# A change to a kernel

A Trainium2 kernel in raw Bass. Each change is traced through the code before it is run; then its result is given, and at the end why.

## The inputs

From the reference program:

~~~python
kernel_name = 'mk_hybrid_d1_jaxref_r8_65fd55'
~~~

The reference program's inputs, by name, type and shape:

~~~text
L0_attn_a_x: float32 [4, 1024, 128]
L0_attn_a_conv_w: float32 [128, 1, 4]
L0_attn_a_conv_b: float32 [128]
L0_attn_a_qk_w: float32 [256, 128]
L0_attn_a_v_w: float32 [256, 128]
L0_attn_a_g_w: float32 [256, 128]
L0_attn_a_g_b: float32 [256]
L0_attn_a_o_w: float32 [128, 256]
L0_attn_a_ln_g: float32 [128]
L0_attn_a_ln_b: float32 [128]
L0_attn_a_freqs: float32 [16, 16]
L0_attn_a_gamma: float32 [16, 1, 1]
L0_attn_b_Wq: float32 [128, 128]
L0_attn_b_Wk: float32 [128, 128]
L0_attn_b_Wv: float32 [128, 128]
L0_attn_b_Wo: float32 [128, 128]
L0_ffn_wqkv: float32 [2, 128, 1536]
L0_ffn_q_scale: float32 [2, 64]
L0_ffn_k_scale: float32 [2, 64]
L0_ffn_wo: float32 [2, 512, 128]
L0_ffn_ln_g: float32 [2, 128]
L0_ffn_ln_b: float32 [2, 128]
L0_ffn_w1: float32 [2, 128, 682]
L0_ffn_b1: float32 [2, 682]
L0_ffn_w2: float32 [2, 341, 128]
L0_ffn_b2: float32 [2, 128]
~~~

## The kernel

This version passes the check below. Parts that the changes do not touch are left out, as marked.

~~~python
import math
from contextlib import ExitStack
import concourse.bass as bass
from concourse import mybir
P = 128
NB, T = 4, 1024
NT = T // P
# ... lines 8 to 13 stand in the diff
AX_X = mybir.AxisListType.X
DEPTH = 2
NH, DH = 8, 64
INNER = NH * DH
NPAIR = NH // 2
WIN = 64
WK = P + WIN
HID_DIM = P * 4 * 2 // 3
NHC = 3
HC = -(-HID_DIM // NHC)
# ... lines 24 to 28 left out
CT = 2
TABLES = 1 + 10 * CT + 1
# ... lines 31 to 38 stand in the diff
MAX_SPLIT = 4
TURN_SLOT = 5
class Count:
    def __init__(self, sem, per, credit=0):
        self.sem, self.per, self.credit = sem, per, credit
    def at(self, g, k):
        return g * self.per + (self.credit + k)
def allocators(nc, ctx, prefix):
    def sb(name, shape, dt=F32):
        return ctx.enter_context(nc.sbuf_tensor(prefix + name, shape, dt))
    def ps(name, shape, dt=F32):
        return ctx.enter_context(nc.psum_tensor(prefix + name, shape, dt))
    def sem(name):
        return nc.alloc_semaphore(prefix + name)
    return sb, ps, sem
class Norm:
    def __init__(self, sem, keep, chunks, banks, dst, rs, sq):
        self.keep, self.chunks, self.banks = keep, chunks, banks
        self.dst, self.rs, self.sq = dst, rs, sq
# ... lines 58 to 105 left out
def ffn_stage(nc, d, keep, stage):
    X, ident, identb = keep["X"], keep["ident"], keep["identb"]
    with nc.cleanup_on_exit(), ExitStack() as ctx:
        sb, ps, sem = allocators(nc, ctx, f"ffn{stage}_")
# ... lines 110 to 116 left out
        COLS = sb("COLS", [P, DEPTH, 3])
        QS = sb("QS", [P, DEPTH, 2, DH])
# ... lines 119 to 127 left out
        QK = sb("QK", [P, 2, 2, NPAIR, P])
# ... lines 129 to 132 left out
        NM = sb("NM", [P, 2, 2, NPAIR])
        DEN = sb("DEN", [P, 2, 2, NPAIR])
        RDEN = sb("RDEN", [P, 2, 2, NPAIR])
        PB = sb("PB", [P, 2, 2, NPAIR, P])
        PT = sb("PT", [P, 2, NPAIR, P])
        OT = sb("OT", [P, 2, NPAIR, NB, P])
        H2, SQ2, RS, HN = (sb(name, [P, NB * P]) for name in ("H2", "SQ2", "RS", "HN"))
        G = sb("G", [HC, NHC, NB * P])
        AG = sb("AG", [HC, NHC, NB * P])
        w0_ps, w1_ps, s_ps, m_ps = (ps(n, [P, 2, 512]) for n in ("w0", "w1", "s", "m"))
        nsq, nrs = [SQ2, H2], [RS, HN]
        s_set, s_qkv, s_qkv1, s_mlp_w, s_wo, s_w2, s_bias, s_folded, s_w1, s_rope, s_rope1, s_scaled, s_zero = (
# ... lines 145 to 153 left out
        scores, negmax, probs, rden, normed = (
            sem(n) for n in ("scores", "negmax", "probs", "rden", "normed"))
# ... lines 156 to 740 left out
def attn_a_stage(nc, d, keep):
    X, ident = keep["X"], keep["ident"]
    with nc.cleanup_on_exit(), ExitStack() as ctx:
        sb, ps, sem = allocators(nc, ctx, "attn_a_")
        XIN = sb("XIN", [P, NB, T])
        XN = sb("XN", [P, NB, PAD + T])
# ... lines 747 to 762 left out
        OUT = sb("OUT", [P, 2, CT, T])
# ... lines 764 to 767 left out
        XC = XIN
# ... lines 769 to 771 left out
        s_gamma, s_pos, s_ident, s_shared, s_w = (sem(n) for n in ("gamma", "pos", "ident", "shared", "w"))
        s_x = [sem(f"x{b}") for b in range(NB)]
        s_set, s_gp, s_tab, s_turns, s_trig, s_sin = (sem(n) for n in ("set", "gp", "tab", "turns", "trig", "sin"))
# ... lines 775 to 1071 left out
        def _(dve):
# ... lines 1073 to 1160 left out
            for w in WINDOWS:
                if w < NU:
# ... lines 1163 to 1172 left out
                    dve.tensor_tensor(A[:, :], cos[:, c, :], Q[:, PAD - 1:PAD - 1 + T], ALU.add).then_inc(kcos, 1)
# ... lines 1174 to 1185 left out
                if w < NU:
                    dve.wait_ge(avg, n + 1)
                    dve.wait_ge(s_ratio, c + 1)
                    dve.tensor_tensor_scan(M[:, :], rdecay[:, c, :], A[:, :], 0.0, ALU.mult, ALU.add).then_inc(summed, 1)
# ... lines 1190 to 1196 left out
def wait(eng, sem, value):
    if not isinstance(value, int) or value > 0:
        eng.wait_ge(sem, value)
def attn_b_stage(nc, d, keep):
    X = keep["X"]
    with nc.cleanup_on_exit(), ExitStack() as ctx:
        sb, ps, sem = allocators(nc, ctx, "attn_b_")
        XN = sb("XN", [P, NB, T])
        XE = sb("XE", [P, T])
# ... lines 1206 to 1231 stand in the diff
        NCH = NB * T // 512
        s_wq, s_wk, s_w, s_set, vq_set = sem("wq"), sem("wk"), sem("w"), sem("set"), sem("vq_set")
        n_centred, n_squared, n_var, n_ln, n_rstd, n_out = (sem("n_centred"), sem("n_squared"), sem("n_var"), sem("n_ln"),
# ... lines 1235 to 1241 stand in the diff
        s_load = [sem(f"load{i}") for i in range(RING)]
        s_rows = [sem(f"rows{i}") for i in range(2)]
        s_back = [[sem(f"back{half}_{i}") for i in range(2)] for half in range(2)]
        s1_mm, s1_read, maxima, parts = sem("s1_mm"), sem("s1_read"), sem("maxima"), sem("parts")
        s2_mm, probs, pv, vq = sem("s2_mm"), sem("probs"), sem("pv"), sem("vq")
# ... lines 1247 to 1282 stand in the diff
                if n == final_step(b):
# ... lines 1284 to 1293 stand in the diff
            return TA[:, w, :], TB[:, w, :]
        def rows_of(n, g):
# ... lines 1296 to 1303 stand in the diff
            for w, (s, names) in enumerate(((s_wq, ("WqT", "WqpT")), (s_wk, ("WkT", "WkpT")))):
                for i in range(2):
# ... lines 1306 to 1342 stand in the diff
                if b >= 2:
                    sp.wait_ge(s1_mm, s1_at["out", b - 2, half] + 1)
# ... lines 1345 to 1347 left out
                cols = slice(half * 512, (half + 1) * 512)
                for g in range(BG):
                    sp.dma_start(DA[rows_of(n, g), b % 2, cols], OS[32 * g + BD:32 * g + 2 * BD, n % 2, cols])\
                      .then_inc(s_back[half][n % 2], 16)
                if (n, half) != (NG - 1, 1):
                    for g in range(BG):
                        sp.dma_start(OA[rows_of(n, g), b % 2, cols], OS[32 * g:32 * g + BD, n % 2, cols])\
# ... lines 1355 to 1362 stand in the diff
            for w in range(2):
                store_parts(0, w)
            for m in range(1, RING):
# ... lines 1366 to 1369 left out
            for n in range(NG):
# ... lines 1371 to 1379 left out
                if n + RING < NG:
                    sp.wait_ge(s2_mm, last_exp(n, NT - 1) + 1)
# ... lines 1382 to 1388 left out
        def _(pe):
# ... lines 1390 to 1414 left out
            def value_product(b):
# ... lines 1416 to 1418 left out
                for t in range(NT):
                    last = pe.matmul(o_ps[t // 4][:, t % 4 * P:(t % 4 + 1) * P], XN[:, b, t * P:(t + 1) * P], Wv[:, :],
                                     start=True, stop=True)
                last.then_inc(v_mm, 1)
# ... lines 1423 to 1448 left out
            for c in range(4, 8):
                w, h = divmod(c - 4, 2)
                if c >= 6:
                    centre(c)
                for i in range(2):
# ... lines 1454 to 1505 stand in the diff
                if (n, j) == (0, 0):
                    pe.wait_ge(v_copied, 2 * NB)
# ... lines 1508 to 1517 stand in the diff
                                     stop=(j == 4 * half + 3), skip_group_check=True)
                last.then_inc(pv, 1)
            def output_unit(b, half):
                k = s1_at["out", b, half]
                wait(pe, s1_read, k - 1)
                pe.wait_ge(s_scaled, 2 * b + half + 1)
                pe.matmul(s1_ps[k % 2][:, :], Wo[:, :], OA[:, b % 2, half * 512:(half + 1) * 512],
                          start=True, stop=True).then_inc(s1_mm, 1)
            FIRST = first_units() - NT
            def step(n, first):
# ... lines 1528 to 1561 stand in the diff
                                    projection_piece(k)
                        for half in halves:
# ... lines 1564 to 1569 left out
            first = 0
            for n in range(-2, NG + 1):
                first = step(n, first)
        @block.scalar
        def _(act):
            act.preload_act_table_set("natural_log_exp_and_others")
            def square(c):
# ... lines 1577 to 1579 left out
                act.activation(n_sq[:, c % 2, :], s1_ps[c % 2][:, :], ACT.Square).then_inc(n_squared, 1)
            def rstd(c):
# ... lines 1582 to 1584 left out
                act.activation(n_rs[:, c % 2, :], o_ps[c % 2][:, :], ACT.Ln, bias=keep["eps"][:, :]).then_inc(n_ln, 1)
                act.wait_ge(n_ln, c + 1)
                act.activation(n_rs[:, c % 2, :], n_rs[:, c % 2, :], ACT.Exp, scale=-0.5).then_inc(n_rstd, 1)
            def first_part(b, w):
                act.wait_ge(rsum, 2 * b + w + 1)
# ... lines 1590 to 1604 stand in the diff
            def copy_values(b):
                act.wait_ge(v_mm, b + 1)
# ... lines 1607 to 1616 left out
            for c in range(2, 4):
                square(c)
# ... lines 1619 to 1626 stand in the diff
                if c >= 6:
                    square(c)
                rstd(c)
            first_part(1, 0)
            copy_values(0)
# ... lines 1632 to 1639 stand in the diff
                hold(3, w)
            copy_values(3)
            act.wait_ge(n_out, NCH)
            def inverse(b, half):
                cols = slice(half * 512, (half + 1) * 512)
                for i in range(2):
                    act.wait_ge(s_back[half][i], 32 * BG * (2 * b + 2))
                act.activation(DA[:, b % 2, cols], DA[:, b % 2, cols], ACT.Ln).then_inc(s_lden, 1)
                act.wait_ge(s_lden, 2 * b + half + 1)
                act.activation(DA[:, b % 2, cols], DA[:, b % 2, cols], ACT.Exp, scale=-1.0).then_inc(s_rden, 1)
            def copy_out(n, half):
                act.wait_ge(pv, pv_at[n, 4 * half + 3, half] + 1)
                if n >= 2:
# ... lines 1653 to 1690 stand in the diff
            act.wait_ge(s1_mm, s1_at["out", NB - 3, 1] + 1)
            for g in range(BG):
                act.dma_start(OA[rows_of(NG - 1, g), (NB - 1) % 2, 512:], OS[32 * g:32 * g + BD, (NG - 1) % 2, 512:])\
                   .then_inc(s_back[1][(NG - 1) % 2], 16)
            for half in range(2):
# ... lines 1696 to 1709 stand in the diff
                dve.wait_ge((s_wq, s_wk)[w], 16 * 4)
                for i in range(2):
                    for h in range(2):
                        turn(0, w, i, h)
# ... lines 1714 to 1726 stand in the diff
                turn_and_add(w)
            remainder(0)
# ... lines 1729 to 1756 stand in the diff
                if m >= 2:
                    dve.wait_ge(s_rows[m % 2], 16 * (m // 2))
                dve.tensor_copy(MT[:, m % 2, :], s1_ps[k % 2][0:PARTS * BG * NT, 0:P]).then_inc(s1_read, 1)
            def scale(b, half):
                cols = slice(half * 512, (half + 1) * 512)
# ... lines 1762 to 1764 left out
            def output_unit(b, half):
                k = s1_at["out", b, half]
                dve.wait_ge(s1_mm, k + 1)
                x = X[:, b * T + half * 512:b * T + (half + 1) * 512]
                dve.tensor_tensor(x, s1_ps[k % 2][:, :], x, ALU.add).then_inc(s1_read, 1)
            for n in range(-2, NG + 1):
# ... lines 1771 to 1783 stand in the diff
                        if slot in (5, 6):
                            scale(b, slot - 5)
                if n == NG:
# ... lines 1787 to 1791 left out
                            output_unit(b, half)
# ... lines 1793 to 1799 stand in the diff
            pool.wait_ge(s_set, SETS)
            def add(b, w, a, c):
                pool.tensor_tensor(a, a, c, ALU.add).then_inc(rsum, 1)
            def turn_and_add(b, w):
                k = 4 * (b - 2) + 2 * w
                a, c = work_buffers(b, w)
                for i, at in enumerate((a, c)):
                    pool.wait_ge(held, k + i + 1)
                    pool.tensor_tensor(at, at, rope[:, 2 * w + i, :], ALU.mult).then_inc(rotated, 1)
# ... lines 1809 to 1827 stand in the diff
                    pool.wait_ge(pv, pv_at[m - 2, NT - 1, 1] + 1)
                pool.tensor_copy(VQ[:, m % 2, :, :, 0:BD].rearrange("p h t e -> p t h e"), VB[:, m, :, :, :])\
                    .then_inc(vq, 1)
            def offsets(m):
                i = m % 2
# ... lines 1833 to 1847 stand in the diff
            parts_of(1)
            turn_and_add(2, 0)
            values(0)
            def select_future(n, j):
                pool.wait_ge(probs, last_exp(n, j) + 1)
                at = PT[:, j % 2, :, 0:P]
# ... lines 1854 to 1875 left out
def output_stage(nc, out, keep):
    X, ident = keep["X"], keep["ident"]
    with nc.cleanup_on_exit(), ExitStack() as ctx:
        sb, ps, sem = allocators(nc, ctx, "out_")
        O = sb("O", [P, NB * NT, P])
        bank = [ps(f"bank{i}", [P, 512]) for i in range(4)]
# ... lines 1882 to 1885 left out
        def _(pe):
            for n in range(N):
                if n >= 4:
                    pe.wait_ge(s_copied, n - 3)
                for i in range(4):
                    at = (4 * n + i) * P
                    last = pe.transpose(bank[n % 4][:, i * P:(i + 1) * P], X[:, at:at + P], ident[:, :])
                last.then_inc(s_turned, 1)
        @block.vector
        def _(dve):
# ... lines 1896 to 1900 left out
        def _(sp):
# ... lines 1902 to 1907 left out
def network(nc, d, out):
    part = lambda name: {k[len(name) + 1:]: v for k, v in d.items() if k.startswith(name + "_")}
    shared = part("shared")
    with ExitStack() as ctx:
        sb = lambda name, shape, dt=F32: ctx.enter_context(nc.sbuf_tensor(name, shape, dt))
        keep = {"X": sb("X", [P, NB * T]), "ident": sb("ident", [P, P]), "identb": sb("identb", [P, P], BF16),
                "mean": sb("mean", [P, P]), "centre": sb("centre", [P, P]), "eps": sb("eps", [P, 1])}
        attn_a_stage(nc, {**shared, **part("attn_a")}, keep)
        ffn_stage(nc, {**shared, **part("ffn")}, keep, 0)
        attn_b_stage(nc, {**shared, **part("attn_b")}, keep)
# ... lines 1918 to 1925 stand in the diff
    m = np.full((2, WIN, 2, 2, WIN), -1e30)
# ... lines 1927 to 1933 left out
    half = np.arange(0, DH, 2, dtype=np.float32)
# ... lines 1935 to 1953 left out
def kernel(**inputs):
# ... lines 1955 to 1958 left out
    a = {name[len("L0_"):]: np.ascontiguousarray(value) for name, value in inputs.items()}
# ... lines 1960 to 1966 stand in the diff
        "shared_identb": np.eye(P, dtype=np.float32).astype(bf16),
        "shared_mean": np.full((P, P), 1.0 / P, np.float32),
        "shared_centre": (np.eye(P) - 1.0 / P).astype(np.float32),
        "shared_eps": np.full((P, 1), EPS, np.float32),
# ... lines 1971 to 1985 left out
        "ffn_band": band_masks(np).astype(bf16),
# ... lines 1987 to 1993 stand in the diff
        "attn_b_WkpT": a["attn_b_Wk"][pairs][by_row].T,
# ... lines 1995 to 1997 left out
    chunked = lambda v: np.concatenate([v, np.zeros(v.shape[:-1] + (NHC * HC - HID_DIM,), v.dtype)], -1)\
# ... lines 1999 to 2010 left out
    for name, value in arrays.items():
        feeds[f"in_{name}_dram"] = np.ascontiguousarray(value)
        d[name] = nc.dram_tensor(f"in_{name}_dram", value.shape, mybir.dt.from_np(value.dtype),
                                 kind="ExternalInput").ap()
# ... lines 2015 to 2017 left out
~~~

## The check

Each version is built for the chip and then run in the instruction-level simulator with its race detector on. The run must end, and the outputs must be finite and agree with the reference within bounds. A version can fail by a data race, a semaphore race, a deadlock, NaN or inf, wrong values, a read of memory that it has not written, or a refusal by the build. The simulator fills memory that was never written with NaN and refuses most reads of bytes that still belong to an earlier tile.

## Change 1, to the kernel above

~~~diff
--- before.py
+++ after.py
@@ -8,6 +8,7 @@
 PAD = 4
 EPS = 1e-5
 F32 = mybir.dt.float32
+F32R = mybir.dt.float32r
 BF16 = mybir.dt.bfloat16
 ALU = mybir.AluOpType
 ACT = mybir.ActivationFunctionType
@@ -31,8 +32,10 @@
 BH, BD = 16, 8
 BG = 4
 NG = NB * BH // BG
-PARTS = 3
-KS9 = PARTS * PARTS * BD
+PARTS = 2
+TERMS = PARTS * PARTS * BD
+NPAR, NPR = 2, 2
+HROWS = P // NPAR
 VCOLS = 32
 RING = 3
 MAX_TILES = (4, 7, 6, 5, 3, 2, 1, 0)
@@ -1206,26 +1209,24 @@
         W = sb("W", [P, 4, P])
         Wv, Wo = sb("Wv", [P, P]), sb("Wo", [P, P])
         rope = sb("rope", [P, 4, T])
-        causal = sb("causal", [P, 2, P], BF16)
+        causal = sb("causal", [P, 2, 2, P + HROWS], BF16)
         TA, TB = sb("TA", [P, 2, T]), sb("TB", [P, 2, T])
-        RP = sb("RP", [P, 2, PARTS, T], BF16)
+        RP = sb("RP", [P, 2, PARTS, T], F32R)
         VB = sb("VB", [P, NG, NT, BG, BD])
         VQ = sb("VQ", [P, 2, BG, NT, VCOLS])
-        QS = sb("QS", [KS9 + PARTS, RING, BG, T], BF16)
-        KS = sb("KS", [KS9 + PARTS, RING, BG, T], BF16)
-        NX = sb("NX", [P, 2, 2, BG, NT])
-        NM = sb("NM", [P, 2, BG * NT])
-        NP = sb("NP", [P, 2, PARTS, BG * NT], BF16)
-        NR = sb("NR", [P, 2, BG * NT])
-        zeros = sb("zeros", [P, BG * NT])
-        MT = sb("MT", [PARTS * BG * NT, 2, P], BF16)
+        QS = sb("QS", [P, RING, NPR, T], F32R)
+        KS = sb("KS", [P, RING, NPR, T], F32R)
+        NX = sb("NX", [P, 2, 3, NPAR, NPR, 4])
+        NP = sb("NP", [P, 2, PARTS, NPAR * NPR, 2, 4], F32R)
+        zeros = sb("zeros", [P, BG, 4])
+        MT = sb("MT", [PARTS * BG * NT, 2, P])
         PT = sb("PT", [P, 2, BG, T])
         OS = sb("OS", [P, 2, T])
         OA, DA = rope[:, 0:2, :], rope[:, 2:4, :]
         s1_ps = [ps(f"s1_{i}", [P, 512]) for i in range(2)]
         o_ps = [ps(f"o_{i}", [P, 512]) for i in range(2)]
         s2_ps = [ps(f"s2_{i}", [P, 1024]) for i in range(2)]
-        qk_dram = nc.dram_tensor("attn_b_qk_parts", (2, PARTS, NB * P, T), BF16, kind="Internal").ap()
+        qk_dram = nc.dram_tensor("attn_b_qk_parts", (2, PARTS, NB * P, T), F32, kind="Internal").ap()
         n_sq = PT[:, 0, 0, :].rearrange("p (a t) -> p a t", a=2)
         n_rs = PT[:, 0, 1, :].rearrange("p (a t) -> p a t", a=2)
         xn_half = half_columns(XN)
@@ -1235,7 +1236,7 @@
                                                             sem("n_rstd"), sem("n_out"))
         ab_mm, v_mm, v_copied = sem("ab_mm"), sem("v_mm"), sem("v_copied")
         turned, held, rotated = sem("turned"), sem("held"), sem("rotated")
-        rsum, p1, r1, p2, p3 = sem("rsum"), sem("p1"), sem("r1"), sem("p2"), sem("p3")
+        rsum, upper, lower = sem("rsum"), sem("upper"), sem("lower")
         s_parts_out = [sem("q_out"), sem("k_out")]
         s_first_rows = sem("first_rows")
         FIRST_ROWS = BG * BD
@@ -1247,36 +1248,47 @@
         o_read = [sem("o_read0"), sem("o_read1")]
         s_lden, s_rden, s_scaled, s_masked = sem("lden"), sem("rden"), sem("scaled"), sem("masked")
         SELECTS = 3
-        SETS, LOADS, WLOADS = 3, 2 * PARTS, 3 + RING
+        SETS, LOADS, ROWS, WLOADS = 2 + 2 * NPAR, 2 * NPAR * PARTS, NPAR * PARTS, 3
         PIECES = 9
-        def max_heads(i, c):
-            pack = BG if (i, c) in ((0, 0), (4, 1)) else 2 if (i, c) in ((1, 0), (5, 1)) else 1
-            return [(g, pack) for g in range(0, BG, pack)]
         def max_group(n, slot):
             m = n + 1 if slot < MAX_SPLIT else n + 2
             return m if 0 <= m < NG else None
         def max_units(slot):
             i = MAX_TILES[slot]
-            return [(i, c, g, pack) for c in range(i // 4 + 1) for g, pack in max_heads(i, c)]
-        def exp_heads(j):
-            pack = 1 if j < 4 else 2 if j < 6 else BG
-            return [(g, pack) for g in range(0, BG, pack)]
+            if i == 0:
+                return [(par, P, [(0, 0, pr) for pr in range(NPR)] + [(4, 1, pr) for pr in range(NPR)])
+                        for par in range(NPAR)]
+            units = []
+            for c in range(1 if i <= 4 else 2):
+                packed = (i, c) in ((1, 0), (5, 1))
+                width = min(512, (i + 1) * P - c * 512)
+                for group in ([range(NPR)] if packed else [[pr] for pr in range(NPR)]):
+                    units += [(par, width, [(i, c, pr) for pr in group]) for par in range(NPAR)]
+            return units
+        def exp_units(j):
+            units = []
+            for half in range(j // 4, 2):
+                n = NPR if piece(j, half)[1] - piece(j, half)[0] <= 256 else 1
+                units += [(half, pr, n) for pr in range(0, NPR, n)]
+            return units
+        def piece(j, half):
+            return max(j * P, half * 512), (half + 1) * 512
         def final_step(b):
             return min(4 * b + 5, NG)
         s1_at, s2_at, pv_at = {}, {}, {}
         for n in range(-2, NG + 1):
             for slot in range(NT):
                 m = max_group(n, slot)
-                units = [] if m is None else max_units(slot)
-                for i, c, g, pack in units[:1]:
-                    s1_at[m, i, c, g] = len(s1_at)
+                units = range(0 if m is None else len(max_units(slot)))
+                for u in units[:1]:
+                    s1_at[m, slot, u] = len(s1_at)
                 if slot == TURN_SLOT and 0 <= n + 1 < NG:
                     s1_at["turn", n + 1] = len(s1_at)
-                for i, c, g, pack in units[1:]:
-                    s1_at[m, i, c, g] = len(s1_at)
+                for u in units[1:]:
+                    s1_at[m, slot, u] = len(s1_at)
                 if 0 <= n < NG:
-                    for g, pack in exp_heads(slot):
-                        s2_at[n, slot, g] = len(s2_at)
+                    for u in range(len(exp_units(slot))):
+                        s2_at[n, slot, u] = len(s2_at)
                     for half in range(slot // 4, 2):
                         pv_at[n, slot, half] = len(pv_at)
             for b in range(NB):
@@ -1284,10 +1296,10 @@
                     for half in range(2):
                         s1_at["out", b, half] = len(s1_at)
         def last_max(m):
-            i, c, g, pack = max_units(MAX_SPLIT - 1)[-1]
-            return s1_at[m, i, c, g]
-        def last_exp(n, j):
-            return s2_at[n, j, exp_heads(j)[-1][0]]
+            slot = MAX_SPLIT - 1
+            return s1_at[m, slot, len(max_units(slot)) - 1]
+        def last_exp(n, j, half=1):
+            return max(s2_at[n, j, u] for u, unit in enumerate(exp_units(j)) if unit[0] <= half)
         def work_buffers(b, w):
             if b == 2:
                 return ((XN[:, 0, :], XN[:, 1, :]), (XE[:, :], XN[:, 2, :]))[w]
@@ -1296,8 +1308,8 @@
             return slice(n % 4 * 32 + g * BD, n % 4 * 32 + (g + 1) * BD)
         def first_units():
             return sum(len(max_units(slot)) for slot in range(NT))
-        def chunk_keys(i, c):
-            return c * 512, min((c + 1) * 512, (i + 1) * P)
+        def rows_for(par, n):
+            return slice(par * HROWS, par * HROWS + n)
         block = ctx.enter_context(nc.Block())
         @block.sync
         def _(sp):
@@ -1306,37 +1318,36 @@
                     sp.dma_start(W[:, 2 * w + i, :], d[names[i]]).then_inc(s, 16)
                     sp.dma_start(rope[:, 2 * w + i, :], d["rope"][:, 2 * w + i, :]).then_inc(s, 16)
             sp.dma_start(Wv[:, :], d["WvT"]).then_inc(s_w, 16)
-            sp.dma_start(causal[:, :, :], d["causal"]).then_inc(s_w, 16)
+            sp.dma_start(causal[:, :, :, :], d["causal"]).then_inc(s_w, 16)
             sp.dma_start(Wo[:, :], d["WoT"]).then_inc(s_w, 16)
-            for k in range(RING):
-                sp.dma_start(KS[KS9:KS9 + PARTS, k, :, :], d["ones"].unsqueeze(1).broadcast_to([PARTS, BG, T]))\
-                  .then_inc(s_w, 16)
             def store_parts(b, w):
-                sp.wait_ge(p3, 2 * b + w + 1)
+                sp.wait_ge(lower, 2 * b + w + 1)
                 lo = 0 if b else FIRST_ROWS
-                sp.dma_start(qk_dram[w][:, b * P + lo:(b + 1) * P, :].rearrange("a c t -> c a t"), RP[lo:P, w, :, :])\
-                  .then_inc(s_parts_out[w], 16)
+                sp.dma_start(qk_dram[w][:, b * P + lo:(b + 1) * P, :].rearrange("a c t -> c a t"),
+                             RP[lo:P, w, :, :].bitcast(F32)).then_inc(s_parts_out[w], 16)
             def store_first_rows(w):
-                sp.wait_ge(p3, w + 1)
-                sp.dma_start(qk_dram[w][:, 0:FIRST_ROWS, :].rearrange("a c t -> c a t"), RP[0:FIRST_ROWS, w, :, :])\
-                  .then_inc(s_first_rows, 16)
+                sp.wait_ge(lower, w + 1)
+                sp.dma_start(qk_dram[w][:, 0:FIRST_ROWS, :].rearrange("a c t -> c a t"),
+                             RP[0:FIRST_ROWS, w, :, :].bitcast(F32)).then_inc(s_first_rows, 16)
             def load(m):
-                rows = slice(m * BG * BD, (m + 1) * BG * BD)
                 if m:
                     sp.wait_ge(s_parts_out[0], 16 * (m // 4 + 1))
                 else:
                     sp.wait_ge(s_first_rows, 16 * 2)
-                for a in range(PARTS):
-                    at = slice(a * PARTS * BD, (a + 1) * PARTS * BD)
-                    q = qk_dram[0][a, rows, :].rearrange("(e g) t -> e (g t)", g=BG).unsqueeze(1)\
-                        .broadcast_to([BD, PARTS, BG * T])
-                    sp.dma_start(QS[at, m % RING, :, :].rearrange("p g t -> p (g t)"), q).then_inc(s_load[m % RING], 16)
-                if m:
-                    sp.wait_ge(s_parts_out[1], 16 * (m // 4 + 1))
-                for a in range(PARTS):
-                    at = slice(a * PARTS * BD, (a + 1) * PARTS * BD)
-                    k = qk_dram[1][:, rows, :].rearrange("c (e g) t -> e c (g t)", g=BG)
-                    sp.dma_start(KS[at, m % RING, :, :].rearrange("p g t -> p (g t)"), k).then_inc(s_load[m % RING], 16)
+                for w, dst in enumerate((QS, KS)):
+                    if m and w:
+                        sp.wait_ge(s_parts_out[1], 16 * (m // 4 + 1))
+                    for par in range(NPAR):
+                        lo = (m * NPAR + par) * BD * NPR
+                        for a in range(PARTS):
+                            at = par * HROWS + a * PARTS * BD
+                            if w:
+                                src = qk_dram[1][:, lo:lo + BD * NPR, :].rearrange("c (e q) t -> e c (q t)", q=NPR)
+                            else:
+                                src = qk_dram[0][a, lo:lo + BD * NPR, :].rearrange("(e q) t -> e (q t)", q=NPR)\
+                                    .unsqueeze(1).broadcast_to([BD, PARTS, NPR * T])
+                            sp.dma_start(dst[at:at + PARTS * BD, m % RING, :, :].rearrange("p q t -> p (q t)").bitcast(F32),
+                                         src).then_inc(s_load[m % RING], 16)
             def store_out(n, half):
                 b = n // 4
                 sp.wait_ge(o_read[half], n + 1)
@@ -1355,8 +1366,12 @@
                           .then_inc(s_back[half][n % 2], 16)
             def rows(m):
                 sp.wait_ge(s1_read, s1_at["turn", m] + 1)
-                sp.dma_start(QS[KS9:KS9 + PARTS, m % RING, :, :].rearrange("a g t -> a (g t)"), MT[:, m % 2, :])\
-                  .then_inc(s_rows[m % 2], 16)
+                for par in range(NPAR):
+                    for a in range(PARTS):
+                        at = par * HROWS + TERMS + 1 + a
+                        of = (a * NPAR + par) * NPR * NT
+                        sp.dma_start(QS[at:at + 1, m % RING, :, :].rearrange("a q t -> a (q t)").bitcast(F32),
+                                     MT[of:of + NPR * NT, m % 2, :]).then_inc(s_rows[m % 2], 16)
             for w in range(2):
                 store_first_rows(w)
             load(0)
@@ -1454,52 +1469,60 @@
                     product(1, w, i, h)
                 mean(c)
             pe.wait_ge(n_out, NCH)
-            def max_unit(m, i, c, g, pack):
-                k = s1_at[m, i, c, g]
-                lo, hi = chunk_keys(i, c)
-                width = hi - lo
+            def mask(at, par, kind, half, n, first):
+                rows = rows_for(par, HROWS)
+                pe.matmul(at, causal[rows, kind, half, 0:P],
+                          causal[rows, kind, half:half + 1, P:P + HROWS].broadcast_to([HROWS, n, HROWS]), start=first,
+                          stop=True, skip_group_check=True)
+            def max_unit(m, slot, u):
+                k = s1_at[m, slot, u]
+                par, width, segments = max_units(slot)[u]
                 bank = s1_ps[k % 2]
+                n = len(segments)
                 wait(pe, s1_read, k - 1)
-                diagonal = hi == (i + 1) * P
+                i, c, _ = segments[0]
+                diagonal = c * 512 + width == (i + 1) * P
                 if diagonal:
-                    at = bank[:, 0:pack * width].rearrange("p (q w) -> p q w", q=pack)[:, :, width - P:width]
-                    pe.matmul(at, keep["identb"][:, :], causal[:, 0:1, :].broadcast_to([P, pack, P]), start=True,
-                              stop=True)
-                for q in range(pack):
-                    last = pe.matmul(bank[:, q * width:(q + 1) * width], QS[0:KS9, m % RING, g + q, i * P:(i + 1) * P],
-                                     KS[0:KS9, m % RING, g + q, lo:hi], start=not diagonal, stop=True,
+                    at = bank[:, 0:n * width].rearrange("p (q w) -> p q w", q=n)
+                    for half in range(2):
+                        lo = width - P + half * HROWS
+                        mask(at[:, :, lo:lo + HROWS], par, 0, half, n, half == 0)
+                rows = rows_for(par, TERMS + 1)
+                for q, (i, c, pr) in enumerate(segments):
+                    last = pe.matmul(bank[:, q * width:(q + 1) * width], QS[rows, m % RING, pr, i * P:(i + 1) * P],
+                                     KS[rows, m % RING, pr, c * 512:c * 512 + width], start=not diagonal, stop=True,
                                      skip_group_check=True)
                 last.then_inc(s1_mm, 1)
             def turn_unit(m):
                 k = s1_at["turn", m]
                 pe.wait_ge(s1_read, k - 1)
-                pe.wait_ge(parts, 4 * (m + 1))
-                pe.matmul(s1_ps[k % 2][0:PARTS * BG * NT, 0:P], NP[:, m % 2, :, :].rearrange("p a i -> p (a i)"),
-                          keep["identb"][:, :], start=True, stop=True).then_inc(s1_mm, 1)
-            def exp_unit(n, j, g, pack):
-                k = s2_at[n, j, g]
-                width = T - j * P
-                pitch = T // pack if j < 7 else P
-                bank = s2_ps[k % 2]
+                pe.wait_ge(parts, PARTS * (m + 1))
+                pe.matmul(s1_ps[k % 2][0:PARTS * BG * NT, 0:P],
+                          NP[:, m % 2, :, :, :, :].rearrange("p a g h i -> p (a g h i)").bitcast(F32),
+                          keep["ident"][:, :], start=True, stop=True).then_inc(s1_mm, 1)
+            def exp_unit(n, j, u):
+                k = s2_at[n, j, u]
+                half, first, pack = exp_units(j)[u]
+                lo, hi = piece(j, half)
+                width = hi - lo
                 wait(pe, probs, k - 1)
-                if (n, j, g) == (0, 0, 0):
+                if (n, j, u) == (0, 0, 0):
                     pe.wait_ge(held, 4 * (NB - 2))
-                if (j, g) == (0, 0):
-                    pe.wait_ge(s_rows[n % 2], 16 * (n // 2 + 1))
-                each = max(1, 512 // pitch)
-                selected = n >= SELECTS
-                for q in range(0, 0 if selected else pack, each):
-                    at = bank[:, q * pitch:q * pitch + each * min(pitch, 512)]\
-                        .rearrange("p (q w) -> p q w", q=each)[:, :, 0:P]
-                    pe.matmul(at, keep["identb"][:, :], causal[:, 1:2, :].broadcast_to([P, each, P]), start=True,
-                              stop=True)
+                if (j, u) == (0, 0):
+                    pe.wait_ge(s_rows[n % 2], 16 * ROWS * (n // 2 + 1))
+                bank = [s2_ps[k % 2][:, par * 512:par * 512 + pack * width] for par in range(NPAR)]
+                masked = n < SELECTS and half == j // 4
+                if masked:
+                    for h in range(2):
+                        for par in range(NPAR):
+                            at = bank[par].rearrange("p (q w) -> p q w", q=pack)[:, :, h * HROWS:(h + 1) * HROWS]
+                            mask(at, par, 1, h, pack, h == 0)
                 for q in range(pack):
-                    for lo in range(0, width, 512):
-                        hi = min(width, lo + 512)
-                        last = pe.matmul(bank[:, q * pitch + lo:q * pitch + hi],
-                                         KS[:, n % RING, g + q, j * P:(j + 1) * P],
-                                         QS[:, n % RING, g + q, j * P + lo:j * P + hi],
-                                         start=(q * pitch + lo) % 512 == 0 if selected else lo > 0, stop=True,
+                    for par in range(NPAR):
+                        rows = rows_for(par, TERMS + 1 + PARTS)
+                        last = pe.matmul(bank[par][:, q * width:(q + 1) * width],
+                                         KS[rows, n % RING, first + q, j * P:(j + 1) * P],
+                                         QS[rows, n % RING, first + q, lo:hi], start=not masked and q == 0, stop=True,
                                          skip_group_check=True)
                 last.then_inc(s2_mm, 1)
             def value_block(n, j, half):
@@ -1508,10 +1531,10 @@
                 if j == 0:
                     wait(pe, o_read[half], n)
                     pe.wait_ge(vq, n + 1)
-                pe.wait_ge(probs, last_exp(n, j) + 1)
+                pe.wait_ge(probs, last_exp(n, j, half) + 1)
                 if n >= SELECTS:
                     pe.wait_ge(s_masked, NT * (n - SELECTS) + j + 1)
-                lo, hi = max(j * P, half * 512), (half + 1) * 512
+                lo, hi = piece(j, half)
                 for g in range(BG):
                     last = pe.matmul(o_ps[half][VCOLS * g:VCOLS * (g + 1), lo - half * 512:512], VQ[:, n % 2, g, j, :],
                                      PT[:, j % 2, g, lo - j * P:hi - j * P], start=(j == 0),
@@ -1528,34 +1551,36 @@
                 for slot in range(NT):
                     m = max_group(n, slot)
                     scores = [] if m is None else max_units(slot)
+                    if m == 0 and slot == MAX_SPLIT:
+                        pe.wait_ge(s_set, SETS)
                     if m is not None and slot == MAX_SPLIT:
                         pe.wait_ge(s_load[m % RING], 16 * LOADS * (m // RING + 1))
-                    heads = exp_heads(slot) if 0 <= n < NG else []
+                    exps = range(len(exp_units(slot)) if 0 <= n < NG else 0)
                     v, j = (n, slot - 1) if slot else (n - 1, NT - 1)
                     halves = list(range(j // 4, 2)) if 0 <= v < NG else []
-                    pieces, done = len(heads) + len(halves), 0
+                    pieces, done = len(exps) + len(halves), 0
                     def some_maxima(done):
-                        for unit in scores[len(scores) * done // pieces:len(scores) * (done + 1) // pieces]:
-                            max_unit(m, *unit)
+                        for u in range(len(scores) * done // pieces, len(scores) * (done + 1) // pieces):
+                            max_unit(m, slot, u)
                         return done + 1
-                    for k, (g, pack) in enumerate(heads):
-                        exp_unit(n, slot, g, pack)
+                    for u in exps:
+                        exp_unit(n, slot, u)
                         done = some_maxima(done)
-                        if slot == TURN_SLOT and k == 0 and n + 1 < NG:
+                        if slot == TURN_SLOT and u == 0 and n + 1 < NG:
                             turn_unit(n + 1)
-                        if len(halves) == 2 and k == len(heads) // 2 - 1:
+                        if len(halves) == 2 and u == len(exps) // 2 - 1:
                             value_block(v, j, halves[0])
                             done = some_maxima(done)
-                        if halves and k == len(heads) - 1:
+                        if halves and u == len(exps) - 1:
                             value_block(v, j, halves[-1])
                             done = some_maxima(done)
-                    if not heads:
-                        for unit in scores[:1]:
-                            max_unit(m, *unit)
+                    if not exps:
+                        for u in range(len(scores))[:1]:
+                            max_unit(m, slot, u)
                         if slot == TURN_SLOT and n == -1:
                             turn_unit(0)
-                        for unit in scores[1:]:
-                            max_unit(m, *unit)
+                        for u in range(len(scores))[1:]:
+                            max_unit(m, slot, u)
                             if m == 0:
                                 before, first = first, first + 1
                                 for k in range((2 * PIECES + 2) * before // FIRST, (2 * PIECES + 2) * first // FIRST):
@@ -1590,15 +1615,12 @@
                 wait(act, s_parts_out[w], 16 * b)
                 if b == 1:
                     act.wait_ge(s_first_rows, 16 * 2)
-                act.activation(RP[:, w, 0, :], work_buffers(b, w)[0], ACT.Copy).then_inc(p1, 1)
-            def second_part(b, w):
-                act.wait_ge(r1, 2 * b + w + 1)
-                act.activation(RP[:, w, 1, :], work_buffers(b, w)[0], ACT.Copy).then_inc(p2, 1)
+                act.activation(RP[:, w, 0, :], work_buffers(b, w)[0], ACT.Copy).then_inc(upper, 1)
             def hold(b, w):
                 if b == 2:
                     act.wait_ge(v_mm, 2 + w)
                 else:
-                    act.wait_ge(p3, 2 + w + 1)
+                    act.wait_ge(lower, 2 + w + 1)
                 for i in range(2):
                     act.wait_ge(ab_mm, 8 * b + 4 * w + 2 * i + 2)
                     act.activation(work_buffers(b, w)[i], s2_ps[i][:, :], ACT.Copy).then_inc(held, 1)
@@ -1619,8 +1641,6 @@
             rstd(2)
             rstd(3)
             first_part(0, 1)
-            for w in range(2):
-                second_part(0, w)
             for c in range(4, 6):
                 square(c)
             for c in range(4, 8):
@@ -1632,8 +1652,6 @@
             first_part(1, 1)
             copy_values(1)
             hold(2, 0)
-            for w in range(2):
-                second_part(1, w)
             hold(2, 1)
             copy_values(2)
             for w in range(2):
@@ -1653,38 +1671,36 @@
                     act.wait_ge(s_back[half][n % 2], 32 * BG * (n // 2))
                 act.activation(OS[:, n % 2, half * 512:(half + 1) * 512], o_ps[half][:, :], ACT.Copy)\
                    .then_inc(o_read[half], 1)
-            def exp_unit(n, j, g, pack):
-                k = s2_at[n, j, g]
-                width = T - j * P
-                pitch = T // pack if j < 7 else P
+            def exp_unit(n, j, u):
+                k = s2_at[n, j, u]
+                half, first, pack = exp_units(j)[u]
+                lo, hi = piece(j, half)
+                width = hi - lo
                 act.wait_ge(s2_mm, k + 1)
-                if g == 0 and (n, j) >= (0, 2):
+                if u == 0 and (n, j) >= (0, 2):
                     v, i = (n, j - 2) if j >= 2 else (n - 1, j + 6)
                     act.wait_ge(pv, pv_at[v, i, 1] + 1)
-                act.activation(PT[:, j % 2, g:g + pack, 0:width],
-                               s2_ps[k % 2][:, 0:pack * pitch].rearrange("p (q w) -> p q w", q=pack)[:, :, 0:width],
-                               ACT.Exp).then_inc(probs, 1)
+                bank = s2_ps[k % 2][:, :].rearrange("p (r x) -> p r x", r=NPAR)[:, :, 0:pack * width]
+                out = PT[:, j % 2, NPAR * first:NPAR * (first + pack), lo - j * P:hi - j * P]
+                if pack > 1:
+                    bank = bank.rearrange("p r (q w) -> p r q w", q=pack)
+                    out = out.rearrange("p (q r) w -> p r q w", r=NPAR)
+                act.activation(out, bank, ACT.Exp).then_inc(probs, 1)
             for n in range(NG):
                 for j in range(NT):
-                    for g, pack in exp_heads(j):
-                        exp_unit(n, j, g, pack)
-                        if (j, g) == (1, 0) and n >= 1:
+                    for u in range(len(exp_units(j))):
+                        exp_unit(n, j, u)
+                        if (j, u) == (1, 0) and n >= 1:
                             copy_out(n - 1, 1)
-                        if (n, j, g) == (0, 1, 1):
+                        if (n, j, u) == (0, 1, 1):
                             for w in range(2):
                                 first_part(2, w)
-                        if (n, j, g) == (0, 6, 0):
-                            for w in range(2):
-                                second_part(2, w)
-                        if (n, j, g) == (1, 5, 0):
+                        if (n, j, u) == (1, 5, 0):
                             for w in range(2):
                                 first_part(3, w)
-                        if (n, j, g) == (1, 7, 0):
-                            for w in range(2):
-                                second_part(3, w)
-                        if n % 4 == 1 and n > 1 and j in (2, 3) and g == 0:
+                        if n % 4 == 1 and n > 1 and j in (2, 3) and u == 0:
                             inverse(n // 4 - 1, j - 2)
-                        if (j, g) == (5, 0):
+                        if (j, u) == (5, 0):
                             copy_out(n, 0)
             copy_out(NG - 1, 1)
             act.wait_ge(o_read[1], NG)
@@ -1696,14 +1712,13 @@
                 inverse(NB - 1, half)
         @block.vector
         def _(dve):
-            dve.memset(NX[:, :, 1, :, 0:4], 3e38).then_inc(s_set, 1)
             def normed(c):
                 dve.wait_ge(n_rstd, c + 1)
                 dve.tensor_tensor(xn_half(c), s1_ps[c % 2][:, :], n_rs[:, c % 2, :], ALU.mult).then_inc(n_out, 1)
             def turn(b, w, i, h):
                 half = slice(h * 512, (h + 1) * 512)
                 dve.wait_ge(ab_mm, 8 * b + 4 * w + (2 * h + i if b else 2 * i + h) + 1)
-                wait(dve, p3, (w + 1) * b)
+                wait(dve, lower, (w + 1) * b)
                 dve.tensor_tensor((TA, TB)[i][:, w, half], s2_ps[i][:, half], rope[:, 2 * w + i, half], ALU.mult)\
                    .then_inc(turned, 1)
             def turn_and_add(w):
@@ -1714,13 +1729,10 @@
                 dve.wait_ge(turned, 4 * w + 4)
                 dve.tensor_tensor(TA[:, w, :], TA[:, w, :], TB[:, w, :], ALU.add).then_inc(rsum, 1)
             def remainder(w):
-                dve.wait_ge(p1, w + 1)
+                dve.wait_ge(upper, w + 1)
                 dve.wait_ge(rsum, w + 1)
-                dve.tensor_tensor(TA[:, w, :], TA[:, w, :], RP[:, w, 0, :], ALU.subtract).then_inc(r1, 1)
-            def third_part(w):
-                dve.wait_ge(p2, w + 1)
-                dve.wait_ge(r1, w + 1)
-                dve.tensor_tensor(RP[:, w, 2, :], TA[:, w, :], RP[:, w, 1, :], ALU.subtract).then_inc(p3, 1)
+                dve.tensor_tensor(RP[:, w, 1, :], TA[:, w, :], RP[:, w, 0, :].bitcast(F32), ALU.subtract)\
+                   .then_inc(lower, 1)
             for c in range(2):
                 normed(c)
             for w in range(2):
@@ -1729,28 +1741,31 @@
             for c in range(2, 4):
                 normed(c)
             remainder(1)
-            for w in range(2):
-                third_part(w)
             for c in range(4, NCH):
                 w, h = divmod(c - 4, 2)
                 for i in range(2):
                     turn(1, w, i, h)
                 normed(c)
-            dve.wait_ge(s_set, SETS)
-            def max_unit(m, i, c, g, pack):
-                k = s1_at[m, i, c, g]
-                lo, hi = chunk_keys(i, c)
+            def max_unit(m, slot, u):
+                k = s1_at[m, slot, u]
+                par, width, segments = max_units(slot)[u]
+                n = len(segments)
+                i, c, pr = segments[0]
                 dve.wait_ge(s1_mm, k + 1)
-                dve.tensor_reduce(NX[:, m % 2, c, g:g + pack, i],
-                                  s1_ps[k % 2][:, 0:pack * (hi - lo)].rearrange("p (q w) -> p q w", q=pack),
-                                  AX_X, ALU.max, negate=True).then_inc(s1_read, 1)
+                if m >= 2 and (slot, u) == (MAX_SPLIT, 0):
+                    dve.wait_ge(parts, PARTS * (m - 1))
+                bank = s1_ps[k % 2][:, 0:n * width]
+                if i == 0:
+                    at, bank = NX[:, m % 2, 0:3:2, par, :, 0], bank.rearrange("p (c q w) -> p c q w", c=2, q=NPR)
+                else:
+                    at = NX[:, m % 2, 2 if c else i // 4, par, pr:pr + n, i % 4]
+                    bank = bank.rearrange("p (q w) -> p q w", q=n)
+                dve.tensor_reduce(at, bank, AX_X, ALU.max, negate=True).then_inc(s1_read, 1)
             def maximum(m):
                 i = m % 2
                 dve.wait_ge(s1_read, last_max(m) + 1)
-                if m >= 2:
-                    dve.wait_ge(parts, 4 * (m - 1))
-                nx = lambda c: NX[:, i, c, :, :].rearrange("p g t -> p (g t)")
-                dve.tensor_tensor(NM[:, i, :], nx(0), nx(1), ALU.min).then_inc(maxima, 1)
+                nx = lambda c: NX[:, i, c, :, :, :].rearrange("p r q t -> p (r q t)")
+                dve.tensor_tensor(nx(1), nx(1), nx(2), ALU.min).then_inc(maxima, 1)
             def turn_unit(m):
                 k = s1_at["turn", m]
                 dve.wait_ge(s1_mm, k + 1)
@@ -1771,13 +1786,13 @@
                 closing = [b for b in range(NB - 1) if n == final_step(b)]
                 for slot in range(NT):
                     m = max_group(n, slot)
-                    scores = [] if m is None else max_units(slot)
-                    for unit in scores[:1]:
-                        max_unit(m, *unit)
+                    scores = range(0 if m is None else len(max_units(slot)))
+                    for u in scores[:1]:
+                        max_unit(m, slot, u)
                     if slot == TURN_SLOT and 0 <= n + 1 < NG:
                         turn_unit(n + 1)
-                    for unit in scores[1:]:
-                        max_unit(m, *unit)
+                    for u in scores[1:]:
+                        max_unit(m, slot, u)
                     if m is not None and slot == MAX_SPLIT - 1:
                         maximum(m)
                     for b in closing:
@@ -1793,7 +1808,14 @@
             dve.wait_ge(s1_read, len(s1_at))
         @block.gpsimd
         def _(pool):
-            pool.memset(zeros[:, :], 0.0).then_inc(s_set, 1)
+            pool.memset(zeros[:, :, :], 0.0).then_inc(s_set, 1)
+            for par in range(NPAR):
+                at = par * HROWS + TERMS
+                pool.wait_ge(s_set, 2 * par + 1)
+                pool.memset(KS[at:at + 1 + PARTS, :, :, :].bitcast(F32), 1.0).then_inc(s_set, 1)
+                pool.wait_ge(s_set, 2 * par + 2)
+                pool.memset(QS[at:at + 1, :, :, :].bitcast(F32), 0.0).then_inc(s_set, 1)
+            pool.wait_ge(s_set, SETS - 1)
             pool.memset(VQ[:, :, :, :, :], 0.0).then_inc(vq_set, 1)
             pool.wait_ge(vq_set, 1)
             pool.memset(VQ[:, :, :, :, BD:2 * BD], 1.0).then_inc(s_set, 1)
@@ -1809,19 +1831,13 @@
                 pool.wait_ge(rotated, k + 2)
                 add(b, w, a, c)
             def remainder(b, w):
-                at = work_buffers(b, w)[0]
-                pool.wait_ge(p1, 2 * b + w + 1)
+                pool.wait_ge(upper, 2 * b + w + 1)
                 pool.wait_ge(rsum, 2 * b + w + 1)
-                pool.tensor_tensor(at, at, RP[:, w, 0, :], ALU.subtract).then_inc(r1, 1)
-            def third_part(b, w):
-                pool.wait_ge(p2, 2 * b + w + 1)
-                pool.wait_ge(r1, 2 * b + w + 1)
-                pool.tensor_tensor(RP[:, w, 2, :], work_buffers(b, w)[0], RP[:, w, 1, :], ALU.subtract).then_inc(p3, 1)
+                pool.tensor_tensor(RP[:, w, 1, :], work_buffers(b, w)[0], RP[:, w, 0, :].bitcast(F32), ALU.subtract)\
+                    .then_inc(lower, 1)
             def parts_of(b):
                 for w in range(2):
                     remainder(b, w)
-                for w in range(2):
-                    third_part(b, w)
             def values(m):
                 pool.wait_ge(v_copied, 2 * (m // 4 + 1))
                 if m >= 2:
@@ -1833,15 +1849,12 @@
                 pool.wait_ge(maxima, m + 1)
                 if m >= 2:
                     pool.wait_ge(s1_mm, s1_at["turn", m - 2] + 1)
-                nm, nr = NM[:, i, :], NR[:, i, :]
-                part = lambda a: NP[:, i, a, :]
-                pool.tensor_tensor(part(0), nm, zeros[:, :], ALU.add).then_inc(parts, 1)
-                pool.wait_ge(parts, 4 * m + 1)
-                pool.tensor_tensor(nr, nm, part(0), ALU.subtract).then_inc(parts, 1)
-                pool.wait_ge(parts, 4 * m + 2)
-                pool.tensor_tensor(part(1), nr, zeros[:, :], ALU.add).then_inc(parts, 1)
-                pool.wait_ge(parts, 4 * m + 3)
-                pool.tensor_tensor(part(2), nr, part(1), ALU.subtract).then_inc(parts, 1)
+                nm = NX[:, i, 0:2, :, :, :].rearrange("p h r q t -> p h (r q) t")
+                part = lambda a: NP[:, i, a, :, :, :].rearrange("p g h t -> p h g t")
+                pool.tensor_tensor(part(0), nm, zeros[:, :, :].unsqueeze(1).broadcast_to([P, 2, BG, 4]), ALU.add)\
+                    .then_inc(parts, 1)
+                pool.wait_ge(parts, PARTS * m + 1)
+                pool.tensor_tensor(part(1), nm, part(0).bitcast(F32), ALU.subtract).then_inc(parts, 1)
             for w in range(2):
                 pool.wait_ge(turned, 8 + 4 * w + 4)
                 add(1, w, *work_buffers(1, w))
@@ -1918,8 +1931,23 @@
         ffn_stage(nc, {**shared, **part("ffn")}, keep, 1)
         output_stage(nc, out, keep)
 def causal_masks(np):
-    low = np.tril(np.ones((P, P), bool))
-    return np.where(np.stack([low, low.T], 1), 0.0, -3e38)
+    r = np.arange(HROWS)[:, None]
+    c = np.arange(HROWS)[None, :]
+    m = np.zeros((HROWS, 2, 2, P + HROWS))
+    low, high, cut = m[..., 0:HROWS], m[..., HROWS:P], m[..., P:]
+    low[:, 0, 0] = r == c
+    cut[:, 0, 0] = -3e38 * (c > r)
+    high[:-1, 0, 1] = (r == c)[:-1]
+    low[-1, 0, 1] = 1.0
+    cut[:, 0, 1] = -3e38 * (c > r)
+    cut[-1, 0, 1] = -3e38
+    low[1:, 1, 0] = (r == c)[1:]
+    high[0, 1, 0] = 1.0
+    cut[:, 1, 0] = -3e38 * (c < r)
+    cut[0, 1, 0] = -3e38
+    high[:, 1, 1] = r == c
+    cut[:, 1, 1] = -3e38 * (c < r)
+    return np.concatenate([m, m], 0)
 def band_masks(np):
     q = np.arange(WIN)[:, None]
     c = np.arange(WIN)[None, :]
@@ -1960,7 +1988,7 @@
     tiles = lambda v: v.reshape(CT, P).T
     column = lambda v: v.reshape(P, 1)
     pairs = np.arange(P) ^ 1
-    by_row = np.arange(P).reshape(NG // NB, BG, BD).transpose(0, 2, 1).reshape(P)
+    by_row = np.arange(P).reshape(NG // NB, NPR, NPAR, BD).transpose(0, 2, 3, 1).reshape(P)
     bf16 = ml_dtypes.bfloat16
     arrays = {
         "shared_ident": np.eye(P, dtype=np.float32),
@@ -1987,7 +2015,6 @@
         "ffn_rope": xpos_tables(np),
         "attn_b_causal": causal_masks(np).astype(bf16),
         "attn_b_rope": rope_tables(np)[by_row],
-        "attn_b_ones": np.ones((PARTS, T), np.float32).astype(bf16),
         "attn_b_WqT": a["attn_b_Wq"][by_row].T,
         "attn_b_WqpT": a["attn_b_Wq"][pairs][by_row].T,
         "attn_b_WkT": a["attn_b_Wk"][by_row].T,
~~~

### Trace

Step 1. The hunks, in order.
- Constants: `F32R`; `PARTS` 3 to 2, `TERMS` = 32, `NPAR` = `NPR` = 2, `HROWS` = 64.
- Buffers: `causal`, `RP`, `QS`, `KS`, `NX`, `NP`, `zeros`, `MT`, `qk_dram` reshaped or retyped; `NM`, `NR` dropped.
- Semaphores: `p1, r1, p2, p3` become `upper, lower`; `SETS` = 6, `LOADS` = 8, `ROWS` = 4, `WLOADS` = 3.
- Schedules: `max_units`, `exp_units`, `s1_at`, `s2_at`, `last_max`, `last_exp`.
- SP: `store_parts`, `load`, `rows`. The ones DMAs go.
- PE: `mask`, `max_unit`, `turn_unit`, `exp_unit`, `value_block`, `step`.
- ACT: `first_part`, `second_part` removed, `exp_unit`.
- DVE: `remainder`, `third_part` removed, `max_unit`, `maximum`.
- Pool: memsets, `remainder`, `offsets`.
- Host: `causal_masks`, `by_row`, the ones array removed.

Step 2. Space. The stage's per-partition bytes: XN 16384, XE 4096, W 2048, Wv and Wo 1024, rope 16384, causal 1536, TA and TB 16384, RP 16384, VB 16384, VQ 8192, QS and KS 49152, NX 384, NP 512, zeros 64, MT 1024, PT 32768, OS 8192, which is 190912. `keep` adds about 18180, giving about 209092. The Trainium skill puts usable SBUF near 208 KiB, or 212992, so about 3900 bytes remain.

Step 3. Schedule order. Does PE issue s1 units in `s1_at` order around the turn? Slot 5 has tile 2: width 384, four units. `exp_units(5)` gives two units, and `halves` has one entry, so `pieces` = 3. After exp 0, `some_maxima(0)` issues `range(0, 4*1//3)`, one unit, then `turn_unit`. This equals `units[:1]`, turn, `units[1:]`, and DVE walks the same order. Slots 2 and 3 have three exp units, and `3 // 2 - 1 = 0` places the first value block; slots 6 and 7 have one exp unit and one half. Each block is issued once.

Step 4. Maxima. Tile 0's unit carries (0,0,0), (0,0,1), (4,1,0), (4,1,1) in four 128-column segments. DVE views them as `c=2, q=NPR` and writes `NX[:, m % 2, 0:3:2, par, :, 0]`: plane 0 for tile 0, plane 2 for tile 4's second chunk. Tiles 5 to 7 fill planes 1 and 2, tiles 1 to 3 fill plane 0. `maximum` takes the minimum of fully written planes 1 and 2, so the removed 3e38 memset is not needed. Reuse of NX is held by `dve.wait_ge(parts, PARTS * (m - 1))`; at m=2 this is 2, both parts of m=0.

Step 5. Mask and bits. Kind 0, half 1: partitions 0 to 63 select cut row 63, all -3e38; partitions 64 to 126 select rows 0 to 62; 127 selects none. Kind 1, half 0: partition 0 none, 1 to 63 `c < r`, 64 to 127 row 0, all masked. Both are causal. The first mask matmul clears the bank; the second and the products run with start False, overwriting clear columns and adding on masked ones. For unmasked exp units only q=0 starts, and q=1 finds its bits clear. Each `par` uses its own row half and its own s2 bank, so the row-tile collision rule in the Trainium skill is not met.

Step 6. Rows and loads. Eight DMAs per group match `LOADS`. Row `a*16 + e*2 + c` pairs q part a with k part c, and `by_row` gives order (par, e, pr), matching `lo`. Memsets put ones in KS rows 32 to 34 and 96 to 98, and zero in QS rows 32 and 96; `rows` fills 33, 34, 97, 98. The MT offset `(a*2+par)*16` agrees with the flattened `a g h i`. `s_set` counts 1, 2, 3, 4, 5, 6, and PE waits for 6 before the first maximum.

Step 7. `s_rows` now gains 64 per group, yet DVE still has `dve.wait_ge(s_rows[m % 2], 16 * (m // 2))`. Can MT be overwritten at m=2 after one of four DMAs? PE's exp at (0,0,0) waits `16 * ROWS * 1` = 64, PE issues turn 2 in step 1, and DVE's copy first waits `s1_mm` for that turn. The short wait is therefore covered transitively.

Step 8. Parts. ACT's `first_part` rounds `work_buffers(b, w)[0]` into `RP[:, w, 0, :]` after `s_parts_out[w]` reaches 16b, so the previous store is complete before either RP part is overwritten. For b=1, `s_first_rows` at 32 implies `lower` is already 2 before Pool's increment to 3. Counting by two engines is thus ordered.

Step 9. What does Pool subtract from? Its new line is `pool.tensor_tensor(RP[:, w, 1, :], TA[:, w, :], RP[:, w, 0, :].bitcast(F32), ALU.subtract)`. The removed version used `at = work_buffers(b, w)[0]`. For b=1 and b=3 `work_buffers` returns `TA[:, w, :]`, so those agree. For b=2 it returns `XN[:, 0, :]` for w=0 and `XE[:, :]` for w=1. `first_part(2, w)` therefore rounds XN or XE, while the remainder reads TA.

Step 10. Is TA a copy of that value at b=2? The ACT preamble runs `hold(2, 0)`, `hold(2, 1)` into XN and XE, then `hold(3, w)` copies batch 3's products into TA and TB. `first_part(2, w)` runs only after exp unit (0,1,1). PE released the first exp only after `held` reached 8, so TA already holds batch 3 data when `upper` reaches 5. Thus `RP[:, w, 1, :]` = batch 3 data minus upper(batch 2), and the two parts sum to about batch 3's TA.

Step 11. Is this used? `store_parts(2, w)` needs `lower` at 5 and 6; DVE's `remainder(w)` serves only batch 0, so these counts come from Pool. The call of `parts_of(2)` is in omitted lines, but the printed producer of `lower` for b≥1 is this function. Groups 8 to 11 then load those parts for Q and K, and batch 2's softmax is formed from wrong scores. Maxima and exponentials use the same wrong scores, so the results likely stay finite: every causal term is bounded by its row maximum, though Pool's selection clears the future keys only after the exponential.

Step 12. Could the misread also be unordered? ACT's writes to TA precede `upper` through the PE and ACT chain. If Pool rotates batch 3 before `parts_of(2)`, the read follows a Pool write without its own wait; that order is in omitted lines and is not assumed. Nothing else printed writes TA then.

Step 13. Remaining risk is F32R operands written through F32 views; the Trainium skill does not say a rounded producer is demanded, and the DMA views avoid a cast on HWDGE. The certain fault on the printed lines is Pool's TA operand for batch 2. The forecast is finite but wrong values, with a race report as the lesser possibility.

Verdict before the run: it gives wrong values (chance of passing: 4 in 100).

### Result

The version passed the check. It also gave the right result on a Trainium2 chip.

## Why change 1 passed

A near version failed with a data race:

~~~text
RaceCondition: Single-core race (core 0)
READ(attn_b_KS) without proper synchronization with prior op WRITE(attn_b_KS) which is Pool instruction #219, but this READ is only synchronized with Pool instructions through #217.
Prior Instruction I-18979 :  PL Memset wait:S[attn_b_set]>=1 out=[dt.float32@attn_b_KS_set+196608:[[6144, 3], [1, 6144]]] mode=Const constant=1065353216  update:S[attn_b_set]++1
[cut]
~~~

From that version to this one:

~~~diff
--- before.py
+++ after.py
@@ -1552,4 +1552,6 @@
                     m = max_group(n, slot)
                     scores = [] if m is None else max_units(slot)
+                    if m == 0 and slot == MAX_SPLIT:
+                        pe.wait_ge(s_set, SETS)
                     if m is not None and slot == MAX_SPLIT:
                         pe.wait_ge(s_load[m % RING], 16 * LOADS * (m // RING + 1))
@@ -1745,5 +1747,4 @@
                     turn(1, w, i, h)
                 normed(c)
-            dve.wait_ge(s_set, SETS)
             def max_unit(m, slot, u):
                 k = s1_at[m, slot, u]
~~~

The new ones and zero rows were the easiest thing to break. Pool now writes KS rows 32 to 34 and 96 to 98 and QS rows 32 and 96, while the loads fill only the 32 rows below each block. `max_unit` on PE reads `rows_for(par, TERMS + 1)`, 33 rows, so the first maximum already touches row 32.

`s_load` counts DMAs only and here does not cover those memsets. The line that does is `pe.wait_ge(s_set, SETS)` under `if m == 0 and slot == MAX_SPLIT`. At n = -2, slot 4 gives m = 0, so it stands before the first maximum; later KS and QS reads follow on PE. `s_set` climbs 1 (zeros), 2, 3, 4, 5 (KS, QS twice), 6 (VQ ones), so 6 covers all.

The near version had no such wait on PE. It had `dve.wait_ge(s_set, SETS)` on DVE and Pool's own `pool.wait_ge(s_set, SETS)`, and neither holds PE's matmul back. Its message names the Pool memset at offset 196608 = 32 × 6144, three partitions of 1.0, waiting `attn_b_set]>=1`: the par 0 KS rows. In the printed code only PE's matmuls read KS, and the first of them is the first maximum; the part of the message that is shown gives no reader id. The rule, from code and message: the wait must stand on the engine that reads, or reach it transitively through its other waits. No chip run of the near version is shown.

The trace in hindsight. Step 9 went wrong by misquoting. Pool's new line reads `pool.tensor_tensor(RP[:, w, 1, :], work_buffers(b, w)[0], RP[:, w, 0, :].bitcast(F32), ALU.subtract)`. The line with `TA[:, w, :]` belongs to DVE's `remainder(w)`, which serves batch 0 only, where TA is the right buffer. For b = 2 Pool therefore subtracts from XN or XE, the same source that `first_part(2, w)` rounds. Comparing the two `remainder` definitions in the Vector and Pool hunks would have shown it.

Steps 10 to 12 build on the wrong operand: TA does hold batch 3 by then, but nothing for batch 2 reads it. Step 13 ranks a fault that the code does not contain, and the passing version has none of it.

Step 6 did reach the real risk and its closing line, in one clause, without noting that the wait had to hold PE back. The space sum, the `s_rows` argument in step 7 and the maxima planes in step 4 hold on recount.

To carry over. When constant rows move from DMA loads to memsets on another engine, check that the engine that reads them waits on the memset count, directly or transitively, before its first read. When two engines define helpers of the same name, quote each operand from its own block.
